# A change to a kernel

A Trainium2 kernel in raw Bass. Each change is traced through the code before it is run; then its result is given, and at the end why.

## The inputs

From the reference program:

~~~python
kernel_name = 'mk_decoder_preln_d1_seqx_r4_ac97d9'
~~~

The reference program's inputs, by name, type and shape:

~~~text
x: float32 [4, 512, 256]
ctx_1024: float32 [4, 512, 256]
mask_Bx1xSxS2_if1: int32 [4, 1, 512, 512]
L0_attn_ln_scale: float32 [256]
L0_attn_ln_bias: float32 [256]
L0_attn_w_qkv: float32 [256, 768]
L0_attn_w_proj: float32 [256, 256]
L0_attn_b_proj: float32 [256]
L0_xattn_Wq: float32 [256, 256]
L0_xattn_bq: float32 [256]
L0_xattn_Wk: float32 [256, 256]
L0_xattn_bk: float32 [256]
L0_xattn_Wv: float32 [256, 256]
L0_xattn_bv: float32 [256]
L0_xattn_Wo: float32 [256, 256]
L0_xattn_bo: float32 [256]
L0_ffn_gate_W: float32 [256, 8]
L0_ffn_mlp_W1: float32 [4, 256, 1024]
L0_ffn_mlp_b1: float32 [4, 1024]
L0_ffn_mlp_W2: float32 [4, 1024, 256]
L0_ffn_mlp_b2: float32 [4, 256]
L0_ffn_kan_ln_g0: float32 [4, 256]
L0_ffn_kan_ln_b0: float32 [4, 256]
L0_ffn_kan_sl_W0: float32 [4, 2048, 512]
L0_ffn_kan_sl_b0: float32 [4, 512]
L0_ffn_kan_ln_g1: float32 [4, 512]
L0_ffn_kan_ln_b1: float32 [4, 512]
L0_ffn_kan_sl_W1: float32 [4, 4096, 256]
L0_ffn_kan_sl_b1: float32 [4, 256]
~~~

## The kernel

This version passes the check below. Parts that the changes do not touch are left out, as marked.

~~~python
from contextlib import ExitStack
import numpy as np
import concourse.bass as bass
from concourse import mybir
F32 = mybir.dt.float32
F32R = mybir.dt.float32r
BF16 = mybir.dt.bfloat16
I32 = mybir.dt.int32
U32 = mybir.dt.uint32
ALU = mybir.AluOpType
ACT = mybir.ActivationFunctionType
AX_X = mybir.AxisListType.X
P = 128
B, S, D = 4, 512, 256
TT = S // P
NT = B * TT
KC = D // P
H, HD = 16, 16
HP = H // 2
HG = H // 4
GP = HP // HG
PAD = 32
# ... lines 23 to 25 left out
SCORE_SCALE = 1.0 / float(np.sqrt(HD))
# ... lines 27 to 37 left out
def inverse_deviation(settled, moments, variance, inverse, guess, bits):
# ... lines 39 to 42 left out
    for _ in range(3):
        settled(dve.tensor_tensor(guess, inverse, inverse, ALU.mult))
        settled(dve.tensor_tensor(guess, guess, variance, ALU.mult))
        settled(dve.tensor_scalar(guess, guess, -0.5, 1.5, ALU.mult, ALU.add))
        settled(dve.tensor_tensor(inverse, inverse, guess, ALU.mult))
def attention(nc, cross, X, psum, const, dram, load_constants=None, prepare_constants=None, store=None):
    k = "x" if cross else "s"
# ... lines 50 to 56 stand in the diff
    LN = 1 if cross else 2
    NORM_STEPS = TT * LN - 1
    S_BANK, C_BANK, ITEM_BANK, O_BANK = 0, 2, 5, 7
    def items(g, first=False, last=False):
        units = [([], []) for _ in range(UNITS)]
        def put(u, *item, late=False):
            units[u][late].append(item)
        ahead, group = divmod(g + 2, HG)
        if not (last and ahead):
            for i, (at_k, at_q) in enumerate(((2, 3), (5, 6)) if g == 2 else ((0, 1), (2, 5))):
# ... lines 67 to 78 stand in the diff
                put(4, "T", 1, 1, late=True)
            put(5, "T", 1, SRC * KC - 2, late=True)
            put(6, "T", 1, SRC * KC - 1)
        if g == 2 and not last:
            put(0, "K", 1, 0)
            put(1, "Q", 1, 0)
            put(4, "V", 1, 0, late=True)
            put(5, "V", 1, 1, late=True)
        if g == 3 and not last:
            put(6, "K", 1, 1)
            put(7, "Q", 1, 1, late=True)
            if cross:
# ... lines 91 to 96 stand in the diff
        prologue += [(kind, 0, GP * c + i) for i in range(GP) for kind in ("KD", "QD")]
    SCORES_FROM = prologue.index(("QD", 0, GP - 1)) + 1
    prologue += [("V", 0, i) for i in range(2)]
    if cross:
        prologue += [("MT", 0, t) for t in range(TT)]
    prologue += [("M", 0, 0)]
    count = lambda units: sum(len(early + late) for early, late in units)
    END = [("OUT", 0, 0), ("OUT", 0, 1)]
    IN_FIRST = len(prologue) + count(items(0, first=True))
    IN_ROUND = sum(count(items(g)) for g in range(HG))
    assert IN_ROUND % 2 == 0
    SPLIT_OF = {("T", i): i for i in range(SRC * KC)}
    SPLIT_OF.update({(kind, c): SRC * KC + 2 * c + i for c in range(KC) for i, kind in enumerate(("K", "Q"))})
    with ExitStack() as ctx:
        def sb(name, shape, dt=F32):
            return ctx.enter_context(nc.sbuf_tensor(f"{k}_{name}", shape, dt))
        def sem(name):
            return ctx.enter_context(nc.semaphore(f"{k}_{name}"))
        wq, wk, wv = ([sb(f"{n}_{part}", [P, KC, D], F32R) for part in "hl"] for n in ("wq", "wk", "wv"))
# ... lines 116 to 118 left out
        moments = sb("moments", [P, LN, NT, 2])
        inverse, work = sb("inverse", [P, LN, NT]), sb("work", [P, 3, NT])
# ... lines 121 to 124 left out
        KT, V, max_cols = const["KT"], const["V"], const["max_cols"]
        QT = sb("QT", [P, HP, S], F32R)
        V_next = Z
        neg_max = sb("neg_max", [P, 2, TT, 4])
# ... lines 129 to 144 left out
        scores_ready, max_ready, max_split = sem("scores_ready"), sem("max_ready"), sem("max_split")
        scoresT_ready, probs_ready = sem("scoresT_ready"), sem("probs_ready")
        sums_turned, inverted, spread, normed = sem("sums_turned"), sem("inverted"), sem("spread"), sem("normed")
        av_ready, even_out, odd_out, norm_step = sem("av_ready"), sem("even_out"), sem("odd_out"), sem("norm_step")
        if cross:
            CTX = sb("CTX", [P, TT, D])
            mask = sb("mask", [P, TT, S], I32)
            mask_bias, mask_biasT = sb("mask_bias", [P, TT, S], BF16), sb("mask_biasT", [P, TT, S], BF16)
            bias_kq = sb("bias_kq", [P, KC, 2])
            bias_v = sb("bias_v", [P, D])
            ctx_in, mask_in, mask_ready = sem("ctx_in"), sem("mask_in"), sem("mask_ready")
# ... lines 156 to 196 left out
        def load(sp):
# ... lines 198 to 206 left out
            if cross:
                one(mask[:], dram["mask"].rearrange("b (t p) s -> b p t s", p=P)[0], mask_in)
# ... lines 209 to 220 left out
        def normalise_first(dve):
# ... lines 222 to 227 left out
            for t in range(TT):
                ins = applied(dve, LN - 1, Z[:, t, :], X[:, t, :] if cross else X1[:, t, :], 0, t)
                ins.then_inc(z_ready, 1) if t == TT - 1 else settled.link(ins)
            settled.settle()
            stats_steps.append(settled.n)
# ... lines 233 to 242 left out
        def mark_keys(act):
            act.wait_ge(const_in, 48)
            for j in range(4):
                rows = KT[96:P, :, :].rearrange("p (g j) s -> p g j s", j=4)[:, :, j, :]
                act.copy(rows, const["select_max"][96:P, j:j + 1].unsqueeze(2).to_broadcast([32, HG, S])
# ... lines 248 to 252 left out
        def clear(pool):
            even, odd = (V[:].rearrange("p t (a o j) d -> p (t a) o j d", o=2, j=4)[:, :, o] for o in range(2))
            for n, (at, value) in enumerate(((max_cols[:].bitcast(F32), 0.0), (V[:], 0.0),
                                             (even[:, :, :, HD:HD + 1], 1.0), (odd[:, :, :, 0:1], 1.0))):
                pool.memset(at, value).then_inc(cleared, 1)
                pool.wait_ge(cleared, n + 1)
        def sections(eng, prepare, step):
            prepare()
            step(0, 0, (0, len(prologue)), True, False)
            with eng.Fori(0, B - 1) as b:
                n = IN_FIRST
                for g in range(1, HG + 1):
                    step(b + g // HG, g % HG, (b, n), False, False)
                    n += count(items(g % HG))
            n = IN_FIRST
            for g in range(1, HG):
                step(B - 1, g, (B - 1, n), False, True)
                n += count(items(g, last=True))
# ... lines 271 to 273 left out
        def bank_of(at):
            return psum[:, ITEM_BANK + at[1] % 2, :]
        def wait_item(eng, at):
            eng.wait_ge(item_ready, at[0] * IN_ROUND + at[1] + 1)
        def wait_read(eng, at):
            eng.wait_ge(item_read[at[1] % 2], at[0] * (IN_ROUND // 2) + at[1] // 2 + 1)
        with nc.Block() as block:
            if not cross:
                @block.sync
                def _(sp):
                    load(sp)
                    split.begin(sp)
# ... lines 286 to 288 left out
            if cross:
                @block.sync
                def _(sp):
# ... lines 292 to 294 left out
                    with sp.Fori(1, B) as b:
# ... lines 296 to 298 left out
                        sp.wait_ge(mask_ready, b * TT)
                        sp.dma_start(mask[:], mask_rows[bass.ds(b, 1)].rearrange("o p t s -> (o p) t s")
                                     ).then_inc(mask_in, 16)
            @block.gpsimd
            def _(pool):
# ... lines 304 to 315 left out
                def low_part(item, b, n):
                    kind, _, i = item
                    s = SPLIT_OF[kind, i]
                    if kind == "T":
                        hi, lo = (x[:, i // KC, i % KC, :] for x in (source_h, source_l))
                    else:
                        hi, lo = (x[:, i, "KQ".index(kind), :] for x in (base_h, base_l))
                    wait_read(pool, n)
                    pool.tensor_tensor(lo, full[:, s % 2, :], hi.bitcast(F32), ALU.subtract).then_inc(low_ready, 1)
                def place_values(b, g):
                    at = V_next[:].rearrange("p t (h d) -> p t h d", h=H)
                    pool.sem_inc(const["pool_waited"], 1)
                    pool.tensor_copy(V[:, :, 4 * g:4 * g + 4, g % 2 * HD:(g % 2 + 1) * HD], at[:, :, 4 * g:4 * g + 4, :]).then_inc(v_placed, 1)
                def convert_mask(b, t):
                    pool.sem_inc(const["pool_waited"], 1)
                    pool.tensor_scalar(mask_bias[:, t, :], mask[:, t, :], 0.0, MASKED,
                                       ALU.is_equal, ALU.mult).then_inc(mask_ready, 1)
                def split_weighted(b, pair):
                    at = b * (2 * GPAIRS) + 2 * pair + 2
                    pool.wait_ge(normed, b * GPAIRS + pair + 1)
# ... lines 336 to 339 left out
                def prepare():
# ... lines 341 to 346 left out
                    for i, item in enumerate(prologue):
# ... lines 348 to 352 left out
                        if cross and item == ("K", 0, 0):
                            pool.wait_ge(mask_in, 16)
                            convert_mask(0, 0)
                            convert_mask(0, 1)
                        if item == ("Q", 0, 0):
                            if cross:
                                convert_mask(0, 2)
                                convert_mask(0, 3)
                            low_weights(pool, 2)
                        if item == ("Q", 0, 1):
                            low_weights(pool, 3)
                        if item == ("V", 0, 0):
                            pool.wait_ge(small_in, SMALL)
                            add_residual(0)
                        if item == ("V", 0, 1):
                            wait_read(pool, n)
# ... lines 369 to 381 stand in the diff
                            wait_read(pool, values)
                            for v in range(3):
                                pool.wait_ge(av_ready, b * NT + 4 * v + 4)
                                place_values(b + 1, v)
                        if u == 5 and g == 0 and not first:
                            pool.wait_ge(av_ready, b * NT)
                            place_values(b, 3)
                        if u == 4 and g % 2 == 0 and not first:
                            split_weighted(b - 1 if g == 0 else b, (g // 2 - 1) % GPAIRS)
                        for item in early + late:
# ... lines 392 to 397 stand in the diff
                split_weighted(B - 1, GPAIRS - 1)
                pool.wait_ge(norm_step, 2 * GPAIRS * B + 2)
            @block.tensor
            def _(pe):
                ident, ident_b, ident_r = const["ident"], const["ident_b"], const["ident_r"]
                def item_products(item, b, n):
                    kind, ahead, i = item
                    b = b + ahead
# ... lines 406 to 408 left out
                    if kind == "T":
# ... lines 410 to 416 left out
                    elif kind in ("K", "Q"):
                        pe.wait_ge(low_ready, b * SPLITS + (KC if kind == "K" else SRC * KC))
                        if isinstance(b, int) and b == 0:
                            pe.wait_ge(w_low, 1 if kind == "K" else 2)
                        (wh, wl), s = (wk, 0) if kind == "K" else (wq, SRC - 1)
# ... lines 422 to 426 left out
                    elif kind == "V":
# ... lines 428 to 438 left out
                    elif kind in ("KD", "QD"):
                        c, which = i // 4, "KQ".index(kind[0])
                        pe.wait_ge(low_ready, b * SPLITS + SPLIT_OF[kind[0], c] + 1)
                        for part, x in enumerate((base_h, base_l)):
                            ins = pe.matmul(out, const["select"][:, i % 4, which, part, :], x[:, c, which, :],
                                            start=(part == 0), stop=(part == 1))
                    elif kind == "MT":
                        pe.wait_ge(mask_ready, b * TT + TT)
                        for t in range(TT):
                            ins = pe.transpose(out[:, 0:S // 2].bitcast(BF16)[:, t * P:(t + 1) * P],
                                               mask_bias[:, t, i * P:(i + 1) * P], ident_b)
                    elif kind == "M":
                        pe.wait_ge(max_split, b * HG + i + 1)
# ... lines 452 to 454 left out
                    elif kind == "OUT":
                        pe.wait_ge(norm_step, b * (2 * GPAIRS) + 2 * GPAIRS + 2)
                        for t in (2 * i, 2 * i + 1):
                            at = slice(t * P, (t + 1) * P)
                            terms = [(OT_h[:, g, at], w[:, g, :]) for g in range(GPAIRS) for w in (wo_h, wo_l)]
                            terms += [(OT_l[:, g, at], wo_h[:, g, :]) for g in range(GPAIRS)]
                            for j, (lhsT, rhs) in enumerate(terms):
                                ins = pe.matmul(out[:, (t % 2) * D:(t % 2 + 1) * D], lhsT, rhs,
                                                start=(j == 0 and t % 2 == 0), stop=(j == len(terms) - 1),
# ... lines 464 to 470 stand in the diff
                              start=True, stop=True).then_inc(scores_ready, 1)
                def scores_transposed(b, g, u, i):
                    t, pair = u // 2, GP * g + u % 2
                    c = 2 * (UNITS * g + u) + i
                    if c >= 3:
                        pe.wait_ge(probs_ready, b * TILES + c - 2)
                    elif c == 0 and not (isinstance(b, int) and b == 0):
                        pe.wait_ge(probs_ready, b * TILES)
                    out_c = psum[:, C_BANK + c % 3, :]
# ... lines 480 to 484 left out
                def weighted_values(b, g, t):
                    pe.wait_ge(probs_ready, b * TILES + 4 * (TT * g + t) + 4)
                    if t == 0:
                        pe.wait_ge(v_placed, b * HG + g + 1)
                        if g % 2:
                            pe.wait_ge(even_out, b * GPAIRS + g // 2 + 1)
                        elif not (isinstance(b, int) and b == 0 and g == 0):
                            pe.wait_ge(odd_out, b * GPAIRS + g // 2)
                    for j in range(4):
                        ins = pe.matmul(psum[PAD * j:PAD * j + PAD, O_BANK, :], V[:, t, 4 * g + j, :],
# ... lines 495 to 497 left out
                def prepare():
# ... lines 499 to 501 left out
                    for i, item in enumerate(prologue[:-1]):
                        if item == ("KD", 0, 0):
# ... lines 504 to 507 left out
                        if i == SCORES_FROM:
                            for back in (1, 2):
                                wait_read(pe, (0, i - back))
                        if i >= SCORES_FROM:
                            for _ in range(min(3, SCORES - s)):
                                scores(0, 0, s)
                                s += 1
# ... lines 515 to 532 stand in the diff
                            item_products(item, b, n)
                            n = next_item(n)
                        next_scores()
                        scores_transposed(b, g, u, 1)
                        if u == 1 and not first:
# ... lines 538 to 544 stand in the diff
                n = sections(pe, prepare, step)
                weighted_values(B - 1, HG - 1, TT - 1)
                for item in END:
                    item_products(item, B - 1, n)
                    n = next_item(n)
            @block.scalar
            def _(act):
                def read_item(item, b, n):
                    kind, ahead, i = item
                    b = b + ahead
                    if kind not in ("T", "K", "Q", "KD", "QD", "M"):
# ... lines 556 to 558 left out
                    if kind in ("T", "K", "Q"):
                        s = SPLIT_OF[kind, i]
                        if not (isinstance(b, int) and b == 0 and s < 2):
                            act.wait_ge(low_ready, b * SPLITS + s - 1)
                        if kind == "T":
                            hi = source_h[:, i // KC, i % KC, :]
                        else:
                            hi = base_h[:, i, "KQ".index(kind), :]
                        for out in (full[:, s % 2, :], hi):
                            if kind == "T" and cross:
                                ins = act.activation(out, src, ACT.Copy)
                            elif kind == "T":
                                ins = act.activation(out, src, ACT.Identity, bias=ln_affine[:, 1, i:i + 1],
                                                     scale=ln_affine[:, 0, i:i + 1])
                            else:
                                scale = SCORE_SCALE if kind == "Q" else 1.0
                                if cross:
                                    bias = bias_kq[:, i, "KQ".index(kind):"KQ".index(kind) + 1]
                                    ins = act.activation(out, src, ACT.Identity, bias=bias, scale=scale)
                                else:
                                    ins = act.activation(out, src, ACT.Copy, scale=scale)
                    elif kind == "KD":
                        for j in range(2):
                            ins = act.activation(KT[0:96, 2 * i + j, :], src[0:96], ACT.Copy,
                                                 scale=const["keep_head"][0:96, j:j + 1])
                    elif kind == "QD":
                        ins = act.copy(QT[:, i, :], src)
                    elif kind == "M":
                        ins = act.copy(QT[96:P, GP * i:GP * i + GP, :],
                                       src[96:P].unsqueeze(1).to_broadcast([32, GP, S]))
                    ins.then_inc(item_read[n[1] % 2], 1)
                def exponentials(b, g, u):
# ... lines 591 to 593 left out
                    for i in range(2):
                        c = 2 * (UNITS * g + u) + i
                        act.wait_ge(scoresT_ready, b * TILES + c + 1)
                        act.activation(probsT[:, t % 2, 2 * (u % 2) + i, :], psum[:, C_BANK + c % 3, :],
                                       ACT.Exp).then_inc(probs_ready, 1)
                def take_even(b, g):
# ... lines 600 to 602 left out
                    for half in range(2):
                        ins = act.activation(OT[:, half, :], psum[:, O_BANK, :], ACT.Copy, scale=const["halves"][:, half:half + 1])
# ... lines 605 to 620 left out
                def step(b, g, n, first, last):
                    for u, (early, late) in enumerate(items(g, first, last)):
                        for item in early:
# ... lines 624 to 628 left out
                        for item in late:
# ... lines 630 to 633 left out
            def _(dve):
                def read_item(item, b, n):
                    kind, ahead, i = item
                    b = b + ahead
                    if kind not in ("V", "MT", "OUT"):
# ... lines 639 to 642 left out
                    if kind == "V":
                        if not (isinstance(b, int) and b == 0):
                            dve.wait_ge(v_placed, b * HG)
# ... lines 646 to 650 left out
                    elif kind == "MT":
                        ins = dve.tensor_copy(mask_biasT[:, i, :], src[:, 0:S // 2].bitcast(BF16))
                    elif kind == "OUT":
# ... lines 654 to 657 left out
                    if kind == "OUT":
# ... lines 659 to 663 left out
                def layer_norm_tile(b, k, steps):
                    i, t = divmod(k, TT)
                    if k == 0:
                        dve.wait_ge(v_placed, b * HG)
                        if not cross:
                            dve.wait_ge(residual_step, b * 2)
                    if i == 1:
                        steps.settle()
                    src = tile_of(X, b, t) if i == 0 else X1[:, t, :]
                    dst = Z[:, t, :] if i == LN - 1 else X1[:, t, :]
                    ins = applied(dve, i, dst, src, b, t)
                    if k == LN * TT - 1:
                        ins.then_inc(z_ready, 1)
# ... lines 677 to 689 stand in the diff
                    ins.then_inc(max_ready, 1)
                    if s == SCORES - 1:
                        dve.wait_ge(max_ready, b * (SCORES * HG) + SCORES * g + SCORES)
                        hi = max_cols[:, :, 96:100]
                        dve.tensor_copy(hi, neg_max[:, g % 2]).then_inc(max_step, 1)
                        dve.wait_ge(max_step, b * HG + g + 1)
                        dve.tensor_tensor(max_cols[:, :, 100:104], neg_max[:, g % 2], hi.bitcast(F32),
                                          ALU.subtract).then_inc(max_split, 1)
                def take_odd(b, pair):
# ... lines 699 to 702 left out
                    for half, out in ((1, packed), (0, sums)):
                        ins = dve.scalar_tensor_tensor(out[:], psum[:, O_BANK, :], const["halves"][:, half:half + 1],
                                                       OT[:, 1 - half, :], ALU.mult, ALU.add)
                    ins.then_inc(odd_out, 1)
                def normalise(b, pair, part):
                    at = b * GPAIRS + pair + 1
                    if part == 0:
                        dve.wait_ge(odd_out, at)
                        dve.transpose(turned[:], sums[:]).then_inc(sums_turned, 1)
                    elif part == 1:
# ... lines 713 to 717 left out
                    elif part == 2:
# ... lines 719 to 721 left out
                    else:
                        dve.wait_ge(spread, at)
                        dve.tensor_tensor(packed[:], packed[:], sums[:], ALU.mult).then_inc(normed, 1)
                def prepare():
                    normalise_first(dve)
                    if not cross:
                        dve.wait_ge(x_rest_in, 16)
                        scratch = OT[:].rearrange("p i (t d) -> p (i t) d", d=D)
                        norms_of(dve, Count(dve, stats_step, stats_steps[0]), range(TT, NT), scratch)
                    for s in range(SCORES):
                        maximum(0, 0, s)
# ... lines 733 to 759 stand in the diff
                n = sections(dve, prepare, step)
                take_odd(B - 1, GPAIRS - 1)
                for part in range(4):
                    normalise(B - 1, GPAIRS - 1, part)
                for item in END:
# ... lines 765 to 769 left out
FC = F // P
# ... lines 771 to 791 left out
def experts(nc, X, psum, const, dram, store):
    with ExitStack() as ctx:
# ... lines 794 to 796 left out
        early = KanParams(nc, ctx, dram)
        first = FirstGroup(nc, ctx)
        with ExitStack() as inner:
# ... lines 800 to 802 left out
            router = make_router(nc, inner, X, psum, const, dram, share, hT_h, hT_l, rows)
            dispatch = Dispatch(nc, inner, psum, const, dram, rows, router, table, store)
            split = KanSplit(nc, inner, "c1", const, dram, store, 16, CHUNKS - 16, const["split"], E * 16, first)
            mlp_experts(nc, X, psum, const, dram, share, hT_h, hT_l, router, dispatch, split, early, first, table, store, summed_in)
        kan_experts(nc, psum, const, early, first, table, store, summed_in)
R_BANK = 6
class FirstGroup:
    AHEAD = 2
    def __init__(self, nc, ctx):
        with ExitStack() as before:
            def sb(name, shape, dt=F32):
                return before.enter_context(nc.sbuf_tensor(name, shape, dt))
# ... lines 815 to 832 left out
def make_router(nc, ctx, X, psum, const, dram, share, hT_h, hT_l, rows):
    STEPS = (3 * TT + 15) + TT - 2 + 2 + 2 * TT + 4 + 2 + 1
    def sb(name, shape, dt=F32):
        return ctx.enter_context(nc.sbuf_tensor(f"r_{name}", shape, dt))
    def sem(name):
        return ctx.enter_context(nc.semaphore(f"r_{name}"))
# ... lines 839 to 858 left out
    pair = psum[:, R_BANK:R_BANK + 2, :]
# ... lines 860 to 910 left out
        at = bass.ds(b * S, S)
# ... lines 912 to 921 left out
    def vector(dve, b, settled=None):
# ... lines 923 to 993 left out
        return {"steps": settled, "norm": norm_h, "h0": norm_h0, "top": top_logit, "chances": find_chances, "places": find_places,
# ... lines 995 to 1002 left out
class Dispatch:
    STEPS = 30
    def __init__(self, nc, ctx, psum, const, dram, rows, router, table, store):
        def sb(name, shape, dt=F32):
            return ctx.enter_context(nc.sbuf_tensor(f"d_{name}", shape, dt))
        def sem(name):
            return ctx.enter_context(nc.semaphore(f"d_{name}"))
        self.nc, self.const, self.dram, self.rows, self.router, self.table, self.store = (
            nc, const, dram, rows, router, table, store)
        self.psum = psum[:, R_BANK, 0:2 * NT * E].rearrange("p (w t e) -> p w t e", w=2, e=E)
        self.sums = sb("sums", [P, 2, P])
        self.onehot, self.chosen = sb("onehot", [P, NT, 2, E]), sb("chosen", [P, NT, E])
        self.scan, self.place = sb("scan", [P, 2, 8 + NT, E]), sb("place", [P, NT, E])
        self.spot, self.index_f = sb("spot", [P, NT, 2, E]), sb("index_f", [P, NT * 2])
        self.index = sb("index", [P, NT * 2], U32)
        self.size_i, self.size, self.ends, self.hop = (
            sb("size_i", [P, E], I32), sb("size", [P, E]), sb("ends", [P, E]), sb("hop", [P, E]))
        self.past, self.which, self.begin = (
            sb("past", [P, GROUPS + 1, E]), sb("which", [P, GROUPS + 1]), sb("begin", [P, GROUPS + 1]))
# ... lines 1022 to 1047 left out
    def rank(self, pe):
        pe.wait_ge(self.chosen_ready, 1)
        pe.wait_ge(self.router.x_done, B)
        for w in range(2):
            ins = pe.matmul(self.psum[:, w].rearrange("p t e -> p (t e)"), self.sums[:, w, :],
                            self.chosen[:].rearrange("p t e -> p (t e)"), start=True, stop=True)
        ins.then_inc(self.ranks_psum, 1)
    def find_places(self, dve):
        settled, const, scan, r = self.settled, self.const, self.scan, self.router
        ranks, totals = self.psum[:, 0], self.psum[:, 1]
# ... lines 1058 to 1060 left out
        for i in range(4):
            back = 8 - (1 << i)
            settled(dve.tensor_tensor(scan[:, (i + 1) % 2, 8:, :], scan[:, i % 2, 8:, :],
                                      scan[:, i % 2, back:back + NT, :], ALU.add))
        settled(dve.tensor_tensor(self.place[:], scan[:, 0, 8:, :], ranks, ALU.add))
        settled(dve.tensor_tensor(self.place[:], self.place[:], totals, ALU.subtract))
        settled(dve.tensor_tensor(self.place[:], self.place[:],
                                  const["regions"].unsqueeze(1).to_broadcast([P, NT, E]), ALU.add))
        settled(dve.tensor_tensor(self.spot[:], self.onehot[:], self.place[:].unsqueeze(2).to_broadcast(wide), ALU.mult))
        settled(dve.tensor_reduce(self.index_f[:], self.spot[:].rearrange("p t k e -> p (t k) e"), AX_X, ALU.add))
        settled(dve.tensor_scalar(self.index[:], self.index_f[:], float(FAR), None, ALU.add))
# ... lines 1072 to 1074 left out
    def name_groups(self, dve):
# ... lines 1076 to 1089 left out
        settled(dve.tensor_reduce(self.begin[:], self.past[:], AX_X, ALU.add))
        settled(dve.scalar_tensor_tensor(self.begin[:], const["numbers"], float(GS), self.begin[:], ALU.mult, ALU.add))
        settled(dve.tensor_scalar(self.table[:, 0, :], self.begin[:], float(SPARE), None, ALU.min))
        assert settled.base + settled.n == self.STEPS
    def send(self, pool, k):
        for t in range(NT):
            pool.indirect_dma_start(
                out=self.store.listed[0:SPARE, :],
                out_offset=bass.IndirectOffsetOnAxis(ap=self.index[:, 2 * t + k:2 * t + k + 1], axis=0),
# ... lines 1099 to 1109 left out
def split_signals(nc, ctx):
    def sem(what):
        return ctx.enter_context(nc.semaphore(f"c_{what}"))
    return ([sem(f"raw_in{i}") for i in range(KanSplit.RAW)], [sem("kept0"), sem("kept1")],
            sem("high_ready"), sem("low_ready"))
class KanSplit:
    RAW = 4
    def __init__(self, nc, ctx, name, const, dram, store, first, each, signals, done=0, rooms=None):
        def sb(what, depth, dt=F32):
            return ctx.enter_context(nc.sbuf_tensor(f"{name}_{what}", [P, depth, CHUNK], dt))
        assert each % self.RAW == 0
        self.const, self.dram, self.store, self.first, self.each = const, dram, store, first, each
        if rooms is None:
# ... lines 1123 to 1127 left out
    def ends_of(self, e, n):
        one, i = bass.ds(e, 1), self.first + n
# ... lines 1130 to 1136 left out
        at = slice(2 * pair, 2 * pair + 2)
# ... lines 1138 to 1141 left out
    def fetch(self, sp, e, n):
        src, _ = self.ends_of(e, n)
# ... lines 1144 to 1147 left out
    def keep(self, sp, e, n):
        _, dst = self.ends_of(e, n)
        sp.wait_ge(self.low_ready, self.done + e * self.each + n + 1)
        for to, part in zip(dst, (self.high, self.low)):
            sp.dma_start(to, part[:, n % 2].bitcast(F32).rearrange("p (g n) -> p g n", g=to.shape[1])
                         ).then_inc(self.kept[n % 2], 16)
    def begin(self, sp):
        for n in range(self.RAW - 1):
            self.fetch(sp, 0, n)
    def move(self, sp, e):
        for n in range(self.each):
            over, ahead = divmod(n + self.RAW - 1, self.each)
# ... lines 1160 to 1175 left out
def mlp_experts(nc, X, psum, const, dram, share, hT_h, hT_l, router, dispatch, split, early, first, table, store, summed_in):
# ... lines 1177 to 1182 left out
    with ExitStack() as ctx:
        def sb(name, shape, dt=F32):
            return ctx.enter_context(nc.sbuf_tensor(f"m_{name}", shape, dt))
        def sem(name):
            return ctx.enter_context(nc.semaphore(f"m_{name}"))
# ... lines 1188 to 1198 left out
        with nc.Block() as block:
            @block.sync
            def _(sp):
# ... lines 1202 to 1237 left out
            def _(pool):
                def split_weights(e):
# ... lines 1240 to 1251 left out
                    ahead = 0 if e else FC // 2
# ... lines 1253 to 1280 left out
            def _(pe):
# ... lines 1282 to 1337 left out
            def _(act):
# ... lines 1339 to 1363 left out
            def _(dve):
# ... lines 1365 to 1416 left out
class KanParams:
    def __init__(self, nc, ctx, dram):
        def sb(name, shape, dt=F32):
            return ctx.enter_context(nc.sbuf_tensor(f"k_{name}", shape, dt))
        def sem(name):
            return ctx.enter_context(nc.semaphore(f"k_{name}"))
# ... lines 1423 to 1441 left out
def kan_experts(nc, psum, const, early, first, table, store, summed_in):
# ... lines 1443 to 1445 left out
    STEPS = 3 * GT + 15 - 1
# ... lines 1447 to 1458 left out
    with ExitStack() as ctx:
        def sb(name, shape, dt=F32):
            return ctx.enter_context(nc.sbuf_tensor(f"k_{name}", shape, dt))
        def sem(name):
            return ctx.enter_context(nc.semaphore(f"k_{name}"))
# ... lines 1464 to 1474 left out
        w0_in = first.w0_in + [sem(f"w0_in{u}") for u in range(first.AHEAD, U0)]
# ... lines 1476 to 1485 left out
        with nc.Block() as block:
            @block.sync
            def _(sp):
# ... lines 1489 to 1527 left out
            def _(pool):
# ... lines 1529 to 1545 left out
            def _(act):
# ... lines 1547 to 1576 left out
            def _(pe):
# ... lines 1578 to 1638 left out
            def _(dve):
# ... lines 1640 to 1680 left out
                def layer_norm(turn):
                    steps = Count(dve, norm_step, turn * STEPS)
# ... lines 1683 to 1691 left out
                    for t in range(GT):
                        ins = dve.tensor_scalar(Z[:, t, :], Z[:, t, :], moments[:, t, 0:1], inverse[:, t:t + 1],
                                                ALU.subtract, ALU.mult)
                        ins.then_inc(z_normed, 1) if t == GT - 1 else steps.link(ins)
# ... lines 1696 to 1768 left out
        for which, parts in enumerate(((0, 1, 0), (0, 0, 1))):
# ... lines 1770 to 1774 left out
def build(nc, dram, out):
    with ExitStack() as ctx:
        def keep(name, shape, dt=F32):
            return ctx.enter_context(nc.sbuf_tensor(name, shape, dt))
# ... lines 1779 to 1781 left out
        psum = ctx.enter_context(nc.psum_tensor("psum", [P, 8, 512], F32))
        const_in, const_ready, vector_waited, pool_waited = (
            ctx.enter_context(nc.semaphore(n)) for n in (
# ... lines 1785 to 1791 left out
        with ExitStack() as inner:
            def sb(name, shape, dt=F32):
                return inner.enter_context(nc.sbuf_tensor(name, shape, dt))
            ident_r = sb("ident_r", [P, P], F32R)
            select = sb("select", [P, 4, 2, 2, P], F32R)
            const.update(ident_r=ident_r[:], select=select, KT=sb("KT", [P, H, S], F32R),
                         V=sb("V", [P, TT, H, PAD]), max_cols=sb("max_cols", [P, TT, P], F32R))
# ... lines 1799 to 1830 left out
def kernel(**inputs):
# ... lines 1832 to 1840 left out
    dram = {name: nc.dram_tensor(f"in_{name}", a.shape, mybir.dt.from_np(a.dtype), kind="ExternalInput").ap()
# ... lines 1842 to 1846 left out
~~~

## The check

Each version is built for the chip and then run in the instruction-level simulator with its race detector on. The run must end, and the outputs must be finite and agree with the reference within bounds. A version can fail by a data race, a semaphore race, a deadlock, NaN or inf, wrong values, a read of memory that it has not written, or a refusal by the build. The simulator fills memory that was never written with NaN and refuses most reads of bytes that still belong to an earlier tile.

## Change 1, to the kernel above

~~~diff
--- before.py
+++ after.py
@@ -50,7 +50,6 @@
     SRC = 2 if cross else 1
     UNITS = 8
     SCORES = 4 * TT
-    SCORES_IN = (3, 3, 3, 3, 2, 2, 0, 0)
     SPLIT_AT = (1, 2, 3, 7)
     TILES = H * TT
     SPLITS = SRC * KC + 2 * KC
@@ -67,12 +66,12 @@
                 put(at_k, "KD", ahead, GP * group + i)
                 put(at_q, "QD", ahead, GP * group + i, late=(g == 2 and i == 0))
         if not (last and g == HG - 1):
-            put(7, "M", *divmod(g + 1, HG))
+            put(5, "M", *divmod(g + 1, HG))
         if g == 0 and not first:
             if cross:
                 put(2, "MT", 0, TT - 1, late=True)
             put(6, "OUT", -1, 0)
-            put(7, "OUT", -1, 1, late=True)
+            put(7, "OUT", -1, 1)
         if g == 1 and not last:
             if cross:
                 put(1, "T", 1, 0, late=True)
@@ -91,6 +90,22 @@
                 for t in range(TT - 1):
                     put(2 * t + 2, "MT", 1, t, late=True)
         return units
+    def scores_in(g, first, last):
+        units = [[] for _ in range(UNITS)]
+        if not (last and g + 1 == HG):
+            begin = 0 if first else SCORES // 2
+            for s in range(begin, SCORES):
+                units[(s - begin) // ((SCORES - begin) // 4)].append((*divmod(g + 1, HG), s))
+        if not (last and g + 2 >= HG):
+            for s in range(SCORES // 2):
+                units[4 + s // 2].append((*divmod(g + 2, HG), s))
+        return units
+    def place(g, last, kind, i):
+        flat = [item for early, late in items(g, last=last) for item in early + late]
+        return [item[0] == kind and item[2] == i for item in flat].index(True), len(flat)
+    def new_place(g, first, last, kind):
+        flat = [item for early, late in items(g, first, last) for item in early + late]
+        return flat.index((kind, (g + 2) // HG, GP * ((g + 2) % HG)))
     prologue = [("T", 0, i) for i in range(SRC * KC)]
     for c in range(KC):
         prologue += [("K", 0, c), ("Q", 0, c)]
@@ -369,13 +384,8 @@
                             for g in range(HG):
                                 place_values(0, g)
                 def step(b, g, n, first, last):
-                    values = (n[0], n[1] - 3)
+                    values = (n[0], n[1] - count(items(2)) + place(2, False, "V", 1)[0])
                     for u, (early, late) in enumerate(items(g, first, last)):
-                        if cross and not last and g == 2 and 2 <= u < 2 + TT:
-                            if u == 2:
-                                pool.wait_ge(mask_in, b * 16 + 32)
-                            pool.wait_ge(max_ready, b * (SCORES * HG) + SCORES * HG - SCORES + 4 * (u - 2) + 4)
-                            convert_mask(b + 1, u - 2)
                         if u == 6 and g == 2 and not last:
                             add_residual(b + 1)
                         if u == 5 and g == 3 and not last:
@@ -392,6 +402,11 @@
                             if item[0] in ("T", "K", "Q"):
                                 low_part(item, b + 1, n)
                             n = next_item(n)
+                        if cross and not last and g == 2 and 1 <= u <= TT:
+                            if u == 1:
+                                pool.wait_ge(mask_in, b * 16 + 32)
+                            pool.wait_ge(max_ready, b * (SCORES * HG) + SCORES * HG - SCORES // 2 + 2 * u)
+                            convert_mask(b + 1, u - 1)
                         if not cross and u in SPLIT_AT:
                             split.cut(pool, b, len(SPLIT_AT) * g + SPLIT_AT.index(u))
                 n = sections(pool, prepare, step)
@@ -464,7 +479,7 @@
                                                 skip_group_check=True)
                     ins.then_inc(item_ready, 1)
                 def scores(b, g, s):
-                    t, h = s // 4, 4 * g + s % 4
+                    t, h = s % 8 // 2, 4 * g + s // 8 * 2 + s % 2
                     if not (isinstance(b, int) and b == 0 and g == 0 and s < 2):
                         pe.wait_ge(max_ready, b * (SCORES * HG) + SCORES * g + s - 1)
                     pe.matmul(psum[:, S_BANK + s % 2, :], QT[:, h // 2, t * P:(t + 1) * P], KT[:, h, :],
@@ -515,18 +530,27 @@
                     item_products(prologue[-1], 0, (0, len(prologue) - 1))
                     pe.wait_ge(w_low, 4)
                 def step(b, g, n, first, last):
-                    ahead, group = divmod(g + 1, HG)
-                    after = 0 if g == 1 or first else len(items((g - 1) % HG, last=last)[-1][1])
-                    for back in (1, 2):
-                        wait_read(pe, (n[0], n[1] - after - back))
-                    s = 0
+                    begun = n
+                    if first or g == 1:
+                        for back in (1, 2):
+                            wait_read(pe, (n[0], n[1] - back))
+                    else:
+                        old = (g - 1) % HG
+                        needed = [("M", g)]
+                        if not (last and g == HG - 1):
+                            needed += [("KD", GP * ((g + 1) % HG) + 1), ("QD", GP * ((g + 1) % HG) + 1)]
+                        for kind, i in needed:
+                            at, among = place(old, last, kind, i)
+                            wait_read(pe, (n[0], n[1] - among + at))
                     for u, (early, late) in enumerate(items(g, first, last)):
-                        due = 0 if last and ahead else SCORES_IN[u]
-                        def next_scores():
-                            nonlocal due, s
-                            if due:
+                        due = scores_in(g, first, last)[u]
+                        if u == 4 and due:
+                            for kind in ("KD", "QD"):
+                                wait_read(pe, (begun[0], begun[1] + new_place(g, first, last, kind)))
+                        def next_scores(most=1):
+                            for _ in range(min(most, len(due))):
+                                ahead, group, s = due.pop(0)
                                 scores(b + ahead, group, s)
-                                due, s = due - 1, s + 1
                         next_scores()
                         scores_transposed(b, g, u, 0)
                         for item in early:
@@ -538,7 +562,7 @@
                             weighted_values(b - 1 if g == 0 else b, (g - 1) % HG, TT - 1)
                         if u in (3, 5, 7):
                             weighted_values(b, g, u // 2 - 1)
-                        next_scores()
+                        next_scores(SCORES)
                         for item in late:
                             item_products(item, b, n)
                             n = next_item(n)
@@ -677,13 +701,14 @@
                     else:
                         steps.link(ins)
                 def maximum(b, g, s):
-                    bank, out = psum[:, S_BANK + s % 2, :], neg_max[:, g % 2, s // 4, s % 4:s % 4 + 1]
-                    if cross and s % 4 == 0:
-                        dve.wait_ge(mask_ready, b * TT + s // 4 + 1)
+                    bank, out = psum[:, S_BANK + s % 2, :], neg_max[:, g % 2, s % 8 // 2, s // 8 * 2 + s % 2:s // 8 * 2 + s % 2 + 1]
+                    t = s % 8 // 2
+                    if cross and s < SCORES // 2 and s % 2 == 0:
+                        dve.wait_ge(mask_ready, b * TT + t + 1)
                     dve.wait_ge(scores_ready, b * (SCORES * HG) + SCORES * g + s + 1)
                     if cross:
                         dve.sem_inc(const["vector_waited"], 1)
-                        ins = dve.tensor_tensor_reduce(out=bank, in0=bank, in1=mask_bias[:, s // 4, :], scale=-1.0,
+                        ins = dve.tensor_tensor_reduce(out=bank, in0=bank, in1=mask_bias[:, t, :], scale=-1.0,
                                                        scalar=3e38, op0=ALU.add, op1=ALU.min, accum_out=out)
                     else:
                         ins = dve.tensor_reduce(out, bank, AX_X, ALU.max, negate=True)
@@ -733,27 +758,27 @@
                     for i, item in enumerate(prologue[:-1]):
                         read_item(item, 0, (0, i))
                 def step(b, g, n, first, last):
-                    ahead, group = divmod(g + 1, HG)
-                    s = normed = 0
+                    normed = 0
                     if g == 1 and not last:
                         steps = Count(dve, ln_step, b * NORM_STEPS)
+                    parts = {2: (None, None, 0), 3: (None, 1, None, 2), 4: (3,)} if g % 2 == 0 and not first else {}
                     for u, (early, late) in enumerate(items(g, first, last)):
-                        if u == 3 and g % 2 == 0 and not first:
-                            for part in range(4):
+                        due = scores_in(g, first, last)[u]
+                        def next_maximum(most=1):
+                            for _ in range(min(most, len(due))):
+                                ahead, group, s = due.pop(0)
+                                maximum(b + ahead, group, s)
+                        for part in parts.get(u, ()):
+                            if part is None:
+                                next_maximum()
+                            else:
                                 normalise(b - 1 if g == 0 else b, (g // 2 - 1) % GPAIRS, part)
-                                if part < SCORES_IN[u] and not (last and ahead):
-                                    maximum(b + ahead, group, s)
-                                    s += 1
-                        elif not (last and ahead):
-                            for _ in range(SCORES_IN[u]):
-                                maximum(b + ahead, group, s)
-                                s += 1
+                        next_maximum(SCORES)
                         if u == 1 and g % 2 == 0 and not first:
                             take_odd(b - 1 if g == 0 else b, (g // 2 - 1) % GPAIRS)
-                        if not (last and ahead):
-                            if g == 1 and not last and normed < LN * TT:
-                                layer_norm_tile(b + 1, normed, steps)
-                                normed += 1
+                        if g == 1 and not last and normed < LN * TT:
+                            layer_norm_tile(b + 1, normed, steps)
+                            normed += 1
                         for item in early + late:
                             read_item(item, b, n)
                             n = next_item(n)
~~~

### Trace

1. Inventory, in diff order.
   - `SCORES_IN` is dropped.
   - `M` moves from unit 7 to unit 5, and `OUT 1` moves from late to early in unit 7.
   - New helpers: `scores_in`, `place`, `new_place`.
   - Pool: a new `values` index. `convert_mask` moves to units 1..4, after the items, with a new `max_ready` threshold.
   - PE: a new (t, h) mapping in `scores`, new read waits at step start and at u=4, and scores run up to one and a half groups ahead.
   - DVE: new mapping in `maximum`, a changed `mask_ready` wait, and `normalise` parts spread over units 2..4.

2. Schedule of scores.
   - The prologue does all 16 of group 0.
   - Step 0 first: `begin = 0`, so group 1 s=0..15 goes four per unit in units 0..3. Group 2 s=0..7 then goes two per unit in units 4..7.
   - Step 1: group 2 s=8..15, then group 3 s=0..7.
   - Step 2: group 3 s=8..15, then (b+1, 0) s=0..7. Step 3: the same with (b+1, 0) and (b+1, 1).
   - Last round: step 1 is full, step 2 does only group 3 s=8..15, and step 3 does none.
   - Each score is issued once and in global order. So `pe.wait_ge(max_ready, ... + s - 1)` still frees bank `S_BANK + s % 2`; for (b+1,0,0) it asks (b+1)*64-1.
   - DVE pops the same lists, and the leftovers go in `next_maximum(SCORES)`.

3. Mapping. `scores` uses t = s%8//2 and h = 4g + s//8*2 + s%2. `maximum` writes `neg_max[:, g%2, s%8//2, s//8*2+s%2]`. For s=9 both name t=0, head 1 of pair 1 (column 3). The 16 values cover 4x4 once, so `max_cols` columns 96..99 keep their head order.

4. Are Q and K in place for the early half?
   - s<8 reads heads 4g, 4g+1, which is pair 2g only. At u=4 PE waits on the reads of `KD` and `QD` with i = GP*group.
   - In step 0, KD is unit 0 and QD is unit 1. In step 2, they are unit 2 and unit 3 late. All are issued before u=4, so the wait can be met.
   - The tuple `(kind, (g+2)//HG, GP*...)` matches what `put` stores.
   - Pair 2g+1 is awaited at the next step's start: `needed` names i = GP*((g+1)%HG)+1. For g=3 that is i=1 in items(2); for g=0, i=3 in items(3); for g=2, i=7 in items(1). All exist. For last g=3 only M is named.
   - For first or g=1, the last two items are awaited, covering both parities and therefore everything earlier.

5. Could rows 96..127 of QT hold maxima when scores read them? QD copies the full 128 rows. M for group g+1 sits at step g unit 5, after s=15 at unit 3. The ACT copy follows `item_ready`, which PE raises after those scores. M for group g+2 comes only in step g+1 unit 5, after its own second half. The rows stay as QD left them.

6. M needs `max_split`. DVE raises it after s=15 in unit 3 and PE asks in unit 5, so no cycle arises. WAR on `max_cols`: DVE rewrites it for g+1 after `scores_ready` of (g+1, 15), issued by PE after M(g). The Trainium skill says matmuls complete in program order. `neg_max[g%2]` is rewritten by g+2 only after group g+1's split, with its `max_ready` and `max_step` waits in between.

7. The old start wait covered nearly all earlier items. Does the narrower one lose `mask_biasT`?
   - Step 3 cross items: 0 KD, 1 QD, 2 KD, 3 MT0, 4 MT1, 5 QD, 6 M, 7 K, 8 MT2, 9 Q.
   - Step 0 waits on items 6, 2 and 5, so reads through 6 on the even semaphore and 5 on the odd one. MT0 and MT1 are covered.
   - MT2 is not covered by the start waits, but t=2 is first used at u=4. There PE waits on KD, item 10, whose parity count includes item 8. That closes it before `scores_transposed(.., 4, 0)`.
   - MT3 is item 13 (step 0 unit 2 late). M in unit 5 is item 15, in the same bank, so its reuse needs 13 read. The reuse wait is in left-out lines 406 to 408. Moving M earlier brings this ahead of unit 6, where t=3 begins.

8. Mask conversion. Readers of `mask_bias[:, t]` in batch b end with group 3, s = 8+2t+1, a count of 48+8+2t+2 = 58+2t. The wait at u = t+1 is 64-8+2u = 58+2t, exact for t=0 (58) and t=3 (64). MT reads on PE precede these scores. For b+1, DVE waits `mask_ready` >= (b+1)*4+t+1 at s=2t in units 4..7, and Pool supplies t in unit t+1. s>=8 comes later on the same engine, after those waits. `mask_in` stays b*16+32, requested by SP after `mask_ready` b*TT.

9. Deadlock between Pool, DVE and PE in step 2?
   - Pool unit 1 needs count 58, which is DVE unit 0. Pool unit 4 first waits `normed`, which is part 3, the first DVE work of unit 4. It then waits 64, which is DVE unit 3.
   - DVE unit 4 needs only mask t=0, and unit 7 needs t=3 from Pool unit 4.
   - PE's QD in unit 3 needs the low part of Q from Pool unit 1, done before that unit's conversion. No circle.

10. `normalise` parts: part 0 at unit 2 follows `take_odd` at unit 1; 1 and 2 follow in unit 3, 3 in unit 4. Part order is kept. `OUT 0` at unit 6 needs Pool's unit 4 split, already fed. `OUT 1` is early in unit 7, and DVE reads it after two maxima whose scores PE issues in unit 7 without waiting for that read. Step 1's start wait is then met.

11. `values`: at step 3, n minus count(items(2)) is the start of step 2, and adding the place of V 1 lands on the item wanted. Round counts are unchanged because items only move, so the `IN_ROUND` parity assertion holds. No printed line still uses `SCORES_IN`.

12. Weighing. The riskiest new access is the read of `mask_biasT[:, 2]` in step 0, closed by `wait_read(pe, (begun[0], begun[1] + new_place(...)))` at u=4. The early score reads of QT and KT are closed by the same line. Some helper waits are left out, which leaves a little doubt. The expectation is a pass.

Verdict before the run: it passes the check (chance of passing: 86 in 100).

### Result

The version deadlocked.

~~~text
DeadlockException: Deadlock detected!
simulate(): machine quiescent with 15 timeline(s) still parked — deadlock:
  Core 0: PE waits for DVE, DVE waits for PE.
  The program has branches, so an instruction said to be still to come may never run.
  Core 0: PE is stuck at I-1286 (Matmult, kernel.py:431): s_z_ready (Sem128) is 1 and must be >= 2. DVE I-3480 (TensorScalarPtr, kernel.py:187) would add 1, but comes 12 instructions after I-3448, where DVE is stuck.
  Core 0: DVE is stuck at I-3448 (TensorReduce, kernel.py:714): s_scores_ready (Sem132) is 52 and must be >= 53. PE I-1128 (Matmult, kernel.py:485) adds 1 on each pass of its loop, and PE is stuck in that loop at I-1286; 87 more instructions would add to it.
  Core 0: SP is stuck at I-102 (DMACopy, kernel.py:1177): c_low_ready (Sem111) is 7 and must be >= 8. PL I-
~~~

## Trying a fix

In self-attention, PE needs `s_z_ready` 2, batch 1's normalised `Z`, and DVE needs `s_scores_ready` 53 = 16*3 + 4 + 1: group 3, s=4. The new `scores_in` puts that score in step 1, unit 6. PE's wait is likely the product of `T` 0, late in unit 5, so unit 6's scores stand behind it. DVE does one `layer_norm_tile` per unit; with LN = 2, tile 7, which raises `z_ready`, falls in unit 7, behind unit 6's maxima. The old `SCORES_IN` had zeros in units 6 and 7, which left DVE free. SP's line is cut within its PL entry. A repair must finish the eight tiles before unit 6's maxima. Doing LN tiles per unit keeps the new score and item schedules; cross, with LN = 1, is unchanged.

~~~diff
--- before.py
+++ after.py
@@ -778,6 +778,7 @@
                             take_odd(b - 1 if g == 0 else b, (g // 2 - 1) % GPAIRS)
                         if g == 1 and not last and normed < LN * TT:
-                            layer_norm_tile(b + 1, normed, steps)
-                            normed += 1
+                            for _ in range(LN):
+                                layer_norm_tile(b + 1, normed, steps)
+                                normed += 1
                         for item in early + late:
                             read_item(item, b, n)
~~~

Self-attention's tile 7 now falls in unit 3, whose maxima need only PE scores issued before `T` 0, so the circle opens. Tile order, the `settle` calls and `NORM_STEPS` stay the same. Tile 0 still waits for `v_placed` and `residual_step` before any write to `X1` or `Z`. The remaining risk is a fault hidden behind this early stop, in the mask conversion or the narrowed read waits of later steps; the printed counts there agree. Chance of passing: 82 in 100.

The patched version passed the check.

The run confirms that the cycle is gone, and the check found no second fault behind it; the patched version was not run on a chip. PE's wait for `z_ready` stands in left-out lines 410 to 416, the `T` branch, so the try took it from the message. That it is `T` 0 follows from `s_scores_ready` at 52: PE issues unit 6's first score before `T` 1. The patch cures the fault and keeps the change's schedule, but units 4 to 7 of step 1 no longer hold tiles. "A repair must finish the eight tiles before unit 6's maxima" is too strong: moving the `T` items behind the scores could also break the cycle, untested.

## Why change 1 failed

The deciding rule comes from the code: each engine meets its waits in program order, so a signal that an engine owes cannot come before the waits that stand ahead of it in its own stream. What protected these lines was `SCORES_IN` ending in `0, 0`: with no maxima in units 6 and 7, DVE could reach the last tile while PE waited. A chip would hang too, since the Trainium skill's page on debugging hangs names unsatisfiable waits as a cause (not run).

The trace in hindsight. Step 9 was the main deadlock search, and it took only step 2, with Pool's mask conversion; step 6 ruled out a cycle only for `M` and `max_split`. Nothing visited `layer_norm_tile` in step 1 of the self-attention, and the inventory did not list the hunk that re-indents `layer_norm_tile(b + 1, normed, steps)`. Step 2 rested on PE and DVE popping the same lists, which says nothing of the other waits that stand between the scores on PE.

The printed code gives the places: `LN = 1 if cross else 2`, `if k == LN * TT - 1:` and `put(5, "T", 1, SRC * KC - 2, late=True)`, set beside the unit-by-unit schedule in step 2. That the `T` product waits for `z_ready` is not printed; only the message shows it.

Step 10 looked at unit 7 only for `OUT 1`. Step 12's expectation of a pass was false: it weighed reads of data and left-out helper waits, and no step had checked step 1 for a cycle. The schedule in step 2 and the mask counts in step 8 hold.

To carry over. When a wait for another engine is added to an engine's stream or moved earlier in it, look at each signal that the waiting engine gives after it. None of them may be needed by the other engine before it can meet that wait. Do this for every variant and every step (here `LN = 2` and step 1).
